# A change to a kernel

A Trainium2 kernel in Tile for eight cores. Each change is traced through the code before it is run; then its result is given, and at the end why.

## The inputs

From the reference program:

~~~python
kernel_name = 'mk_rec_standalone_d1_rec_r8_aebe8f'
_drawn_inputs = setup_float32
def setup_float32(seed: int=0):
    np.random.seed(seed)
    _w = jnp.asarray
    def _rec_inputs():
        import jax
        import jax.numpy as jnp
        _rk = jax.random.key(0)
        r_w_features = jax.random.uniform(jax.random.fold_in(_rk, 1), (1024, 5120), jnp.float32, 0.0, 1)
        r_b_features = jax.random.uniform(jax.random.fold_in(_rk, 2), (1024, 5120), jnp.float32, 0.0, 1)
        r_white_to_move = jax.random.uniform(jax.random.fold_in(_rk, 3), (1024, 1), jnp.float32, 0.0, 0.999707)
        return (r_w_features, r_b_features, r_white_to_move)
    r_w_features, r_b_features, r_white_to_move = _rec_inputs()
    def _L0_rec_setup():
        import jax, jax.numpy as jnp
        import numpy as np
        INPUT_LAYER_SIZE = 5120
        L1, L2, L3 = (256, 32, 32)
        key = jax.random.key(0)
        ks = jax.random.split(key, 12)
        B = 512
        w_features = jax.random.uniform(ks[0], (B, INPUT_LAYER_SIZE), dtype=jnp.float32)
        b_features = jax.random.uniform(ks[1], (B, INPUT_LAYER_SIZE), dtype=jnp.float32)
        white_to_move = jax.random.uniform(ks[2], (B, 1), dtype=jnp.float32)
        s_in = 1.0 / np.sqrt(INPUT_LAYER_SIZE)
        s1 = 1.0 / np.sqrt(2 * L1)
        s2 = 1.0 / np.sqrt(L2)
        s3 = 1.0 / np.sqrt(L3)
        W_in = jax.random.uniform(ks[3], (L1, INPUT_LAYER_SIZE), jnp.float32, -s_in, s_in)
        b_in = jax.random.uniform(ks[4], (L1,), jnp.float32, -s_in, s_in)
        W1 = jax.random.uniform(ks[5], (L2, 2 * L1), jnp.float32, -s1, s1)
        b1 = jax.random.uniform(ks[6], (L2,), jnp.float32, -s1, s1)
        W2 = jax.random.uniform(ks[7], (L3, L2), jnp.float32, -s2, s2)
        b2 = jax.random.uniform(ks[8], (L3,), jnp.float32, -s2, s2)
        W3 = jax.random.uniform(ks[9], (1, L3), jnp.float32, -s3, s3)
        b3 = jax.random.uniform(ks[10], (1,), jnp.float32, -s3, s3)
        return {'w_features': w_features, 'b_features': b_features, 'white_to_move': white_to_move, 'W_in': W_in, 'b_in': b_in, 'W1': W1, 'b1': b1, 'W2': W2, 'b2': b2, 'W3': W3, 'b3': b3}
    _L0_rec_all = _L0_rec_setup()
    _L0_rec_in = {k: v for k, v in _L0_rec_all.items() if k in ('W_in', 'b_in', 'W1', 'b1', 'W2', 'b2', 'W3', 'b3')}
    del _L0_rec_all
    return {'r_w_features': r_w_features, 'r_b_features': r_b_features, 'r_white_to_move': r_white_to_move, 'L0_rec_W_in': _L0_rec_in['W_in'], 'L0_rec_b_in': _L0_rec_in['b_in'], 'L0_rec_W1': _L0_rec_in['W1'], 'L0_rec_b1': _L0_rec_in['b1'], 'L0_rec_W2': _L0_rec_in['W2'], 'L0_rec_b2': _L0_rec_in['b2'], 'L0_rec_W3': _L0_rec_in['W3'], 'L0_rec_b3': _L0_rec_in['b3']}
def setup_float32(seed=0):
    import zlib
    import numpy as np
    out = dict(_drawn_inputs(seed))
    spreads = {}
    factors = {}
    for name, (base, spread) in spreads.items():
        noise = np.random.default_rng([zlib.crc32(name.encode()), seed]).standard_normal(out[name].shape)
        drawn = base * np.exp(spread * noise) if base else spread * noise
        out[name] = jnp.asarray(drawn.astype(out[name].dtype))
    for name, factor in factors.items():
        out[name] = (out[name] * factor).astype(out[name].dtype)
    return out
def setup_inputs():
    return {k: jnp.asarray(v).astype(jnp.bfloat16) for k, v in setup_float32(0).items()}
~~~

## The kernel

This version passes the check below.

~~~python
import concourse.bass as bass
import concourse.tile as tile
from concourse import mybir
from concourse.libnrt import (
    PhysicalAddress,
    get_dma_mask_from_physical,
    logical_to_physical_core_id,
)
from concourse.masks import make_identity
BF = mybir.dt.bfloat16
F32 = mybir.dt.float32
ALU = mybir.AluOpType
AF = mybir.ActivationFunctionType
POOL = mybir.EngineType.Pool
KG = ("core_b", "hbm")
PE = mybir.EngineType.PE
def input_shard_spec():
    return {
        "r_w_features": ("core_a", KG),
        "r_b_features": ("core_a", KG),
        "L0_rec_W_in": (None, KG),
    }
def _peer(arm, rank):
    first = arm.logical - arm.logical % 8
    return logical_to_physical_core_id(first + rank, arm.node_id_4 & 1, trn_type="TRN2")
def _pick(mask, taken, n):
    got = [e for e in range(16) if (mask >> e) & 1 and not (taken >> e) & 1][:n]
    assert len(got) == n
    return sum(1 << e for e in got)
def kernel(tc, ins, outs):
    nc = tc.nc
    feats = (ins["r_w_features"], ins["r_b_features"])
    W = ins["L0_rec_W_in"]
    t = ins["r_white_to_move"]
    out = outs[0]
    NB = 5
    NC = 8
    GROUPS = ((0, 1, 2), (3, 4), (5, 6))
    NG = len(GROUPS)
    QR = 16
    GR = [QR * len(cs) for cs in GROUPS]
    with (
        tc.sbuf_pool(name="sb", bufs=1) as sb,
        tc.psum_pool(name="acc", bufs=3) as acc,
        tc.psum_pool(name="ps", bufs=1) as ps,
        tc.manual_schedule(),
    ):
        def load(dst, src):
            nc.sync.dma_start(out=dst, in_=src.rearrange("r (a k) -> a r k", a=4))
        WN = [sb.tile([128, 1280], BF, name=f"WN{h}") for h in range(2)]
        FN = [[sb.tile([128, 640], BF, name=f"FN{c}_{x}") for x in range(2)] for c in range(NC)]
        WT = [sb.tile([128, NB, 128], F32, name=f"WT{h}") for h in range(2)]
        FT = [sb.tile([128, NB, 128], F32, name=f"FT{c}") for c in range(NC)]
        def load_w(h):
            load(WN[h][:], W[128 * h : 128 * h + 128])
        def load_f(c):
            for x in range(2):
                load(FN[c][x][:], feats[x][64 * c : 64 * c + 64])
        load_w(0)
        load_f(0)
        load_w(1)
        for c in (1, 2, 3, 4, 7, 5, 6):
            load_f(c)
        zer = sb.tile([128, 512], BF, name="zer")
        nc.vector.memset(zer[:], 0.0)
        ones = sb.tile([1, 256], BF, name="ones")
        nc.vector.memset(ones[:], 1.0)
        dump = sb.tile([1, 256], BF, name="dump")
        nc.scalar.activation(out=dump[:], in_=ones[:], func=AF.Copy)
        def warm(n):
            wps = acc.tile([128, 2, 128], F32, name="pa")
            for i in range(n):
                nc.tensor.matmul(wps[:], zer[:, 0:128], zer[:, 0:256], start=True, stop=True)
        warm(20)
        rvL = [sb.tile([128, 8, 128], BF, name=f"rvL{i}") for i in range(2)]
        fin = sb.tile([1, 1024], BF, name="fin")
        h2 = [sb.tile([33, 128], BF, name=f"h2{i}") for i in range(3)]
        h3 = [sb.tile([33, 128], BF, name=f"h3{i}") for i in range(3)]
        for i in range(2):
            nc.scalar.activation(out=rvL[i][:], in_=zer[:].unsqueeze(1).to_broadcast([128, 2, 512]), func=AF.Copy)
        nc.scalar.activation(out=fin[:], in_=zer[0:1].unsqueeze(1).to_broadcast([1, 2, 512]), func=AF.Copy)
        for i in range(3):
            nc.vector.memset(h2[i][:], 1.0)
            nc.vector.memset(h3[i][:], 1.0)
        ident = sb.tile([128, 128], BF, name="ident")
        make_identity(nc, ident[:])
        nident = sb.tile([128, 128], BF, name="nident")
        nc.scalar.activation(out=nident[:], in_=ident[:], func=AF.Copy, scale=-1.0)
        hident = sb.tile([128, 128], BF, name="hident")
        nc.scalar.activation(out=hident[:], in_=ident[:], func=AF.Copy, scale=0.5)
        g = nc.gpsimd
        bin_ = sb.tile([128, 2], BF, name="bin")
        with nc.allow_non_contiguous_dma(reason="256 biases"):
            g.dma_start(out=bin_[:], in_=ins["L0_rec_b_in"][:].rearrange("(h p) -> p h", h=2))
        b4 = sb.tile([128, 2], F32, name="b4")
        pid = g.partition_id()
        half = (pid // 4) * 512
        tN = sb.tile([128, 2], BF, name="tN")
        tNf = sb.tile([128, 2], F32, name="tNf")
        with nc.allow_non_contiguous_dma(reason="64 rows"):
            g.dma_start(
                out=tN[:],
                in_=t[bass.ds(half + 448, 64), :].rearrange("(i u) o -> o i u", u=2).to_broadcast([4, 32, 2]),
            )
        tO = sb.tile([128, 112], BF, name="tO")
        tO2 = sb.tile([128, 32], F32, name="tO2")
        tq = t[bass.ds(half + (pid % 4) * 16, 7 * 64), :].rearrange("(c r) o -> o c r", r=64)
        g.dma_start(out=tO[:].rearrange("p (c i) -> p c i", i=16), in_=tq[:, :, 0:16].to_broadcast([128, 7, 16]))
        brow = sb.tile([1, 256], BF, name="brow")
        g.dma_start(out=brow[:], in_=ins["L0_rec_b_in"][:].unsqueeze(0))
        b1row = sb.tile([1, 32], BF, name="b1row")
        g.dma_start(out=b1row[:], in_=ins["L0_rec_b1"][:].unsqueeze(0))
        W1N = sb.tile([32, 512], BF, name="W1N")
        g.dma_start(out=W1N[:], in_=ins["L0_rec_W1"][:, :])
        W1T = sb.tile([128, 4, 32], BF, name="W1T")
        W2N = sb.tile([32, 32], BF, name="W2N")
        g.dma_start(out=W2N[:], in_=ins["L0_rec_W2"][:, :])
        W2T = sb.tile([33, 32], BF, name="W2T")
        g.dma_start(out=W2T[32:33, :], in_=ins["L0_rec_b2"][:].unsqueeze(0))
        W3T = sb.tile([33, 1], BF, name="W3T")
        with nc.allow_non_contiguous_dma(reason="32 weights"):
            g.dma_start(out=W3T[0:32, :], in_=ins["L0_rec_W3"][:, :].rearrange("o k -> k o"))
        g.dma_start(out=W3T[32:33, :], in_=ins["L0_rec_b3"][:].unsqueeze(0))
        rv = [sb.tile([128, 4, 4 * n], BF, name=f"rv{i}") for i, n in enumerate(GR)]
        def tr_rows(dst, src, n=2):
            nc.vector.transpose(
                out=dst.rearrange("p b (i u) -> p u b i", u=n),
                in_=src.bitcast(F32).rearrange("p (u b j) -> p u b j", u=n, b=NB),
            )
        def tr_w(h):
            tr_rows(WT[h][:], WN[h][:], 4)
        def tr_f(c):
            for x in range(2):
                tr_rows(FT[c][:, :, 64 * x : 64 * x + 64], FN[c][x][:])
        def bf_view(tile_):
            v = tile_[:].rearrange("p b r -> p (b r)").bitcast(BF)
            return v.rearrange("p (b r e) -> p b e r", b=NB, e=2)
        with tc.collective(
            replica_groups=[list(range(8))],
            shared_outs=[v[:] for v in rv] + [v[:] for v in rvL] + [fin[:]],
            sems=NG + 4,
        ) as cc:
            pa = {}
            def mm(c, h):
                if c not in pa:
                    pa[c] = acc.tile([128, 2, 128], F32, name="pa")
                wv, fv = bf_view(WT[h]), bf_view(FT[min(c, 7)])
                n = 128 if c < 7 else 64
                for k in range(2 * NB):
                    b, e = divmod(k, 2)
                    f = fv[:, b, e]
                    if c >= 7:
                        f = f.rearrange("p (x r) -> p x r", x=2)[:, :, 32 * (c - 7) : 32 * (c - 6)]
                    nc.tensor.matmul(pa[c][:, h, 0:n], wv[:, b, e], f, start=(k == 0), stop=(k == 2 * NB - 1))
            def engines(arm, r, dst, n, taken=0):
                return _pick(get_dma_mask_from_physical(_peer(arm, r), _peer(arm, dst)), taken, n)
            def to(arm, dst, mask, src, ap, sem):
                ph = PhysicalAddress.from_phys(_peer(arm, dst))
                return bass.RemoteDMATransfer(
                    dma_engine_mask=mask, srcs=[src], dsts=[bass.Dst(ap, rid=arm.pa.rid, pnc=ph.pnc, write_sem=sem.sem)]
                )
            def send_group(gi, Eg):
                for arm in tc.SwitchCoreId([POOL], n=512):
                    r = arm.logical % 8
                    A, me = divmod(r, 4)
                    taken, tr = 0, []
                    for d in range(4):
                        m = engines(arm, r, 4 * A + d, 4, taken)
                        taken |= m
                        tr.append(to(arm, 4 * A + d, m, Eg[:, d].rearrange("p h x i -> p (h x i)"), rv[gi][:, me], cc.sems[gi]))
                    cc.remote_dma_fused(tr)
            def got_group(gi):
                cc.wait_inc(cc.sems[gi], 16, acquire=[rv[gi][:]])
            ARRIVALS = ((NG, 64), (NG + 1, 64), (NG + 2, 40), (NG + 3, 16))
            def self_signals():
                for arm in tc.SwitchCoreId([POOL], n=512):
                    r = arm.logical % 8
                    if r:
                        me = PhysicalAddress.from_phys(_peer(arm, r)).pnc
                        for i, n in ARRIVALS:
                            while n > 0:
                                k = min(n, 16)
                                cc.remote_sem_update(cc.sems[i], pid=me, routing_id=arm.pa.rid, dma_engine_mask=engines(arm, r, r, k))
                                n -= k
            def send_last(i):
                sem = cc.sems[NG + i]
                for arm in tc.SwitchCoreId([POOL], n=512):
                    r = arm.logical % 8
                    m = engines(arm, r, 0, 8)
                    tr = [to(arm, 0, m, EL[i][:], rvL[i][:, r], sem)]
                    cc.remote_dma_fused(tr)
            def got_last(i):
                cc.wait_inc(cc.sems[NG + i], 64, acquire=[rvL[i][:]])
            def send_y(i, y, chunks):
                n = len(chunks)
                sem = cc.sems[NG + 2 + i]
                for arm in tc.SwitchCoreId([POOL], n=512):
                    r = arm.logical % 8
                    A, me = divmod(r, 4)
                    taken, tr = 0, []
                    for j, c in enumerate(chunks):
                        m = engines(arm, r, 0, 1, taken)
                        taken |= m
                        row = 512 * A + 64 * c + QR * me
                        tr.append(to(arm, 0, m, y[:, QR * j : QR * j + QR], fin[:, row : row + QR], sem))
                    cc.remote_dma_fused(tr)
            def got_y(i, chunks):
                cc.wait_inc(cc.sems[NG + 2 + i], 8 * len(chunks), acquire=[fin[:]])
            E = [sb.tile([128, 4, 2, 2, n], BF, name=f"E{i}") for i, n in enumerate(GR)]
            EL = [sb.tile([128, 128], BF, name=f"EL{i}") for i in range(2)]
            def evac(c, h):
                v = pa[c][:, h]
                gi = [i for i, cs in enumerate(GROUPS) if c in cs][0]
                at = QR * GROUPS[gi].index(c)
                nc.scalar.activation(
                    out=E[gi][:, :, h, :, at : at + QR].rearrange("p q x i -> p x q i"),
                    in_=v.rearrange("p (x q i) -> p x q i", x=2, q=4),
                    func=AF.Identity,
                    bias=b4[:, h : h + 1],
                )
            NR = [GR[0] + GR[1], GR[2], 128]
            S0 = sb.tile([128, 4, NR[0]], F32, name="S0")
            S1 = ps.tile([128, 2, 2, NR[1]], F32, name="S1")
            S2 = ps.tile([128, 4, 2, 2, 32], F32, name="S2")
            s2 = [sb.tile([128, 2, 4 * GR[i]], F32, name=f"s2{i}") for i in range(2)]
            H1 = {2: sb.tile([128, 4, 2, 2, 32], BF, name="h12")}
            Y = [sb.tile([1, NR[i]], BF, name=f"y{i}") for i in range(3)]
            def reduce0(i):
                o = sum(GR[:i])
                eng = (nc.gpsimd, nc.vector)[i]
                eng.tensor_tensor(s2[i][:], rv[i][:, 0:2], rv[i][:, 2:4], ALU.add)
                s2v = s2[i][:].rearrange("p s (x i) -> p s x i", x=4)
                eng.tensor_tensor(S0[:, :, o : o + GR[i]], s2v[:, 0], s2v[:, 1], ALU.add)
            def reduce1():
                for j, wts in enumerate(((ident, nident), (hident, hident))):
                    for x in range(2):
                        for s in range(4):
                            v = rv[2][:, s].rearrange("p (h x i) -> p h x i", h=2, x=2)[:, :, x]
                            nc.tensor.matmul(S1[:, j], wts[x][:], v, start=(x == 0 and s == 0), stop=(x == 1 and s == 3))
            def reduce2(i):
                for A in range(2):
                    for h in range(2):
                        nc.tensor.matmul(
                            S2[:, 2 * h : 2 * h + 2, A, i],
                            brow[:, 128 * h : 128 * h + 128],
                            ones[:, 0:64].rearrange("p (x i) -> p x i", x=2),
                            start=(h == 0),
                            stop=False,
                        )
                    for s in range(4):
                        nc.tensor.matmul(
                            S2[:, :, A, i],
                            ident[:],
                            rvL[i][:, 4 * A + s].rearrange("p (x i) -> p x i", x=4),
                            start=False,
                            stop=(s == 3),
                        )
                nc.vector.tensor_scalar(H1[2][:, :, :, i], S2[:, :, :, i], 0.0, 1.0, ALU.max, ALU.min)
            def mix(i):
                n = NR[i]
                u = sb.tile([128, 2, n], F32, name=f"u{i}")
                a = sb.tile([128, 4, n], BF, name=f"a{i}")
                H1[i] = sb.tile([128, 4, n], BF, name=f"h1{i}")
                if i == 0:
                    Sv = S0[:].rearrange("p (h c) r -> p h c r", c=2)
                    d = sb.tile([128, 2, n], F32, name="d0")
                    nc.vector.tensor_tensor(d[:], Sv[:, :, 0], Sv[:, :, 1], ALU.subtract)
                    nc.vector.tensor_tensor(u[:], d[:], tO[:, 0:n].unsqueeze(1).to_broadcast([128, 2, n]), ALU.mult)
                    nc.vector.tensor_tensor(a[:, 0:2], Sv[:, :, 1], u[:], ALU.add)
                    nc.vector.tensor_tensor(a[:, 2:4], Sv[:, :, 0], u[:], ALU.subtract)
                else:
                    nc.vector.tensor_tensor(u[:], S1[:, 0], tO2[:].unsqueeze(1).to_broadcast([128, 2, n]), ALU.mult)
                    nc.vector.tensor_tensor(a[:, 0:2], S1[:, 1], u[:], ALU.add)
                    nc.vector.tensor_tensor(a[:, 2:4], S1[:, 1], u[:], ALU.subtract)
                nc.vector.tensor_scalar(H1[i][:], a[:], 0.0, 1.0, ALU.max, ALU.min)
            def l1(i):
                n = NR[i]
                p1 = PL[i][0][:, 0:n]
                nc.tensor.matmul(p1, b1row[:], ones[:, 0:n], start=True, stop=False)
                for m in range(4):
                    k = 2 * (m % 2) + m // 2 if i == 2 else m
                    v = H1[i][:, k].rearrange("p a i r -> p (a i r)") if i == 2 else H1[i][:, k]
                    nc.tensor.matmul(p1, W1T[:, m], v, start=False, stop=(m == 3))
                nc.vector.tensor_scalar(h2[i][0:32, 0:n], p1, 0.0, 1.0, ALU.max, ALU.min)
            def l2(i):
                n = NR[i]
                p2 = PL[i][1][:, 0:n]
                nc.tensor.matmul(p2, W2T[:], h2[i][:, 0:n], start=True, stop=True)
                nc.vector.tensor_scalar(h3[i][0:32, 0:n], p2, 0.0, 1.0, ALU.max, ALU.min)
            def l3(i):
                n = NR[i]
                p3 = PL[i][2][0:1, 0:n]
                nc.tensor.matmul(p3, W3T[:], h3[i][:, 0:n], start=True, stop=True)
                nc.vector.tensor_copy(Y[i][:], p3)
            d7 = sb.tile([128, 640], BF, name="d7")
            p7 = sb.tile([128, 640], BF, name="p7")
            X7 = [sb.tile([128, 640], BF, name=f"X7{x}") for x in range(2)]
            PLL = [ps.tile([32, 3, 128], F32, name=f"PL{i}") for i in range(3)]
            PL = [[p[:, j] for j in range(3)] for p in PLL]
            nc.scalar.activation(out=b4[:], in_=bin_[:], func=AF.Copy, scale=0.25)
            nc.scalar.activation(out=tNf[:], in_=tN[:], func=AF.Copy)
            def chunk(c):
                for h in range(2):
                    mm(c, h)
                if c >= 7:
                    nc.scalar.activation(out=EL[c - 7][:].rearrange("p (h r) -> p h r", h=2), in_=pa[c][:, :, 0:64], func=AF.Copy)
                    return
                for h in range(2):
                    evac(c, h)
            self_signals()
            tr_w(0)
            tr_f(0)
            tr_w(1)
            chunk(0)
            for c in (1, 2):
                tr_f(c)
                chunk(c)
            send_group(0, E[0])
            for c in (3, 4):
                tr_f(c)
                chunk(c)
            send_group(1, E[1])
            got_group(0)
            nc.vector.tensor_tensor(d7[:], FN[7][0][:], FN[7][1][:], ALU.subtract)
            for u in range(2):
                k = slice(320 * u, 320 * u + 320)
                nc.scalar.activation(out=p7[:, k], in_=d7[:, k], func=AF.Copy, scale=tNf[:, u : u + 1])
            tr_f(5)
            nc.vector.tensor_tensor(X7[0][:], FN[7][1][:], p7[:], ALU.add)
            nc.vector.tensor_tensor(X7[1][:], FN[7][0][:], p7[:], ALU.subtract)
            tr_f(6)
            for x in range(2):
                tr_rows(FT[7][:, :, 64 * x : 64 * x + 64], X7[x][:])
            nc.vector.tensor_scalar(tO2[:], tO[:, 80:112], 0.5, None, ALU.subtract)
            reduce0(0)
            chunk(5)
            chunk(6)
            send_group(2, E[2])
            chunk(7)
            send_last(0)
            chunk(8)
            send_last(1)
            got_group(1)
            reduce0(1)
            for a in range(4):
                nc.vector.transpose(out=W1T[32 * a : 32 * a + 32], in_=W1N[:].rearrange("o (m a j) -> o a m j", m=4, a=4)[:, a])
            nc.vector.transpose(out=W2T[0:32, :], in_=W2N[:])
            got_group(2)
            got_last(0)
            got_last(1)
            mix(0)
            warm(8)
            reduce1()
            l1(0)
            reduce2(0)
            l2(0)
            mix(1)
            l1(1)
            reduce2(1)
            l3(0)
            l2(1)
            l1(2)
            send_y(0, Y[0], GROUPS[0] + GROUPS[1])
            l3(1)
            l2(2)
            send_y(1, Y[1], GROUPS[2])
            got_y(0, GROUPS[0] + GROUPS[1])
            got_y(1, GROUPS[2])
            l3(2)
            o3 = out[:, :].rearrange("(a r) o -> o a r", a=2)
            nc.sync.dma_start(out=o3[:, :, 448:512], in_=Y[2][:].rearrange("p (a r) -> p a r", a=2))
        nc.scalar.dma_start(out=o3[:, :, 0:448], in_=fin[:].rearrange("p (a r) -> p a r", a=2)[:, :, 0:448])
~~~

## The check

Each version is built for the chip and then run in the instruction-level simulator with its race detector on. The run must end, and the outputs must be finite and agree with the reference within bounds. A version can fail by a data race, a semaphore race, a deadlock, NaN or inf, wrong values, a read of memory that it has not written, or a refusal by the build. The simulator fills memory that was never written with NaN and refuses most reads of bytes that still belong to an earlier tile. Tile gives a tile its slot at its first write; tiles of one tag take their slots in the order in which the code first writes them, while other ready work may be reordered; a deadlock over slots is found when the kernel is built.

## Change 1, to the kernel above

~~~diff
--- before.py
+++ after.py
@@ -82,6 +82,8 @@
         for i in range(3):
             nc.vector.memset(h2[i][:], 1.0)
             nc.vector.memset(h3[i][:], 1.0)
+        nil = sb.tile([128, 96], BF, name="nil")
+        nc.vector.memset(nil[:], 0.0)
         ident = sb.tile([128, 128], BF, name="ident")
         make_identity(nc, ident[:])
         nident = sb.tile([128, 128], BF, name="nident")
@@ -137,7 +139,7 @@
             return v.rearrange("p (b r e) -> p b e r", b=NB, e=2)
         with tc.collective(
             replica_groups=[list(range(8))],
-            shared_outs=[v[:] for v in rv] + [v[:] for v in rvL] + [fin[:]],
+            shared_outs=[v[:] for v in rv] + [v[:] for v in rvL] + [fin[:], nil[:]],
             sems=NG + 4,
         ) as cc:
             pa = {}
@@ -171,17 +173,19 @@
                     cc.remote_dma_fused(tr)
             def got_group(gi):
                 cc.wait_inc(cc.sems[gi], 16, acquire=[rv[gi][:]])
-            ARRIVALS = ((NG, 64), (NG + 1, 64), (NG + 2, 40), (NG + 3, 16))
             def self_signals():
+                la, lb, y0, y1 = cc.sems[NG : NG + 4]
                 for arm in tc.SwitchCoreId([POOL], n=512):
                     r = arm.logical % 8
                     if r:
                         me = PhysicalAddress.from_phys(_peer(arm, r)).pnc
-                        for i, n in ARRIVALS:
-                            while n > 0:
-                                k = min(n, 16)
-                                cc.remote_sem_update(cc.sems[i], pid=me, routing_id=arm.pa.rid, dma_engine_mask=engines(arm, r, r, k))
-                                n -= k
+                        for k, (n, sems) in enumerate(((16, (la, lb, y0, y1)), (16, (la, lb, y0)), (8, (la, lb, y0)), (8, (la, lb)), (16, (la, lb)))):
+                            m = engines(arm, r, r, n)
+                            tell = [bass.Dst(rid=arm.pa.rid, pnc=me, write_sem=s.sem) for s in sems]
+                            first = bass.Dst(nil[:, 16 * k + 16 : 16 * k + 32], rid=arm.pa.rid, pnc=me, write_sem=sems[0].sem)
+                            cc.remote_dma_fused(
+                                [bass.RemoteDMATransfer(dma_engine_mask=m, srcs=[nil[:, 0:16]], dsts=[first], tell=tell[1:])]
+                            )
             def send_last(i):
                 sem = cc.sems[NG + i]
                 for arm in tc.SwitchCoreId([POOL], n=512):
@@ -316,15 +320,16 @@
                 tr_f(c)
                 chunk(c)
             send_group(0, E[0])
-            for c in (3, 4):
-                tr_f(c)
-                chunk(c)
-            send_group(1, E[1])
-            got_group(0)
+            tr_f(3)
+            chunk(3)
+            tr_f(4)
             nc.vector.tensor_tensor(d7[:], FN[7][0][:], FN[7][1][:], ALU.subtract)
             for u in range(2):
                 k = slice(320 * u, 320 * u + 320)
                 nc.scalar.activation(out=p7[:, k], in_=d7[:, k], func=AF.Copy, scale=tNf[:, u : u + 1])
+            chunk(4)
+            send_group(1, E[1])
+            got_group(0)
             tr_f(5)
             nc.vector.tensor_tensor(X7[0][:], FN[7][1][:], p7[:], ALU.add)
             nc.vector.tensor_tensor(X7[1][:], FN[7][0][:], p7[:], ALU.subtract)
~~~

### Trace

1. The hunks, in order.
   - A new SBUF tile `nil` [128, 96] BF is zeroed by VectorE.
   - `shared_outs` gains `nil[:]`.
   - `ARRIVALS` goes. `self_signals` now issues five one-transfer `cc.remote_dma_fused` calls per nonzero rank, each from `nil[:, 0:16]` into a 16-column slice of `nil`, signalling sems NG..NG+3 through `write_sem` and `tell`.
   - The d7 subtract (VectorE) and the two p7 activations (ScalarE) move ahead of `chunk(4)`, `send_group(1, E[1])` and `got_group(0)`.

2. Space and legality of `nil`. It takes 96 * 2 = 192 bytes per partition, which is small growth. `nc.vector.memset(nil[:], 0.0)` is an ordinary SBUF write of the whole tile. The memset stands before `tc.collective`, and no later engine instruction writes `nil`.

3. Does every arrival total still match its wait? NG is 3, so `cc.sems[NG : NG + 4]` is sems 3, 4, 5, 6, and `sems=NG + 4` allocates 7. The loop trips:
   - k=0, n=16: la, lb, y0, y1 reach 16, 16, 16, 16.
   - k=1, n=16: 32, 32, 32, 16.
   - k=2, n=8: 40, 40, 40, 16.
   - k=3, n=8: 48, 48, 40, 16.
   - k=4, n=16: 64, 64, 40, 16.

   The waits are `cc.wait_inc(cc.sems[NG + i], 64, ...)` twice, and `8 * len(chunks)` with 5 and 2 chunks, that is 40 and 16. The removed table was also 64, 64, 40, 16. All four agree.

4. Does a DMA on n engines count n? In `send_last`, eight ranks each use 8 engines towards rank 0, and the wait is for 64. In `send_group`, four senders with 4 engines each make 16. So the count is one per engine of the mask. The Trainium skill's DMA page likewise has each participating engine's last descriptor post a strongly ordered +1. The first semaphore is therefore right. The printed lines do not show how `tell` expands. Read as the same one count per engine on each further semaphore, it gives the totals of step 3; nothing printed contradicts that reading.

5. Can a semaphore be met by the wrong increments? On rank 0 the branch `if r:` skips the self signals, so 64 comes only from the eight `send_last` transfers, and 40 and 16 from `send_y`. On ranks 1 to 7 nobody sends to those sems, because `to(arm, 0, ...)` targets rank 0 only; only the five self transfers count. Each wait takes the entire total, so no subset in flight can satisfy it early.

6. Do the five transfers overlap? Destinations are `nil[:, 16 * k + 16 : 16 * k + 32]`: 16:32 for k=0, 48:64 for k=2, 80:96 for k=4. The last ends exactly at 96. The source is always 0:16, so no write touches what another transfer reads or writes, whatever order the engines finish in. Both sides are [128, 16]. Masks come from `engines(arm, r, r, n)` with n of 16 or 8; the removed code also drew 16 from that same mask, so `_pick`'s assert holds.

7. Is the source written before it is read, and are the destination writes ordered after the memset? The transfer reads `nil[:, 0:16]`, which the memset wrote as part of the whole tile, so the read dependency makes Pool wait for that memset. It is a single instruction, so the same wait covers columns 16:96. A self transfer is already used with `to` when d equals me in `send_group`, so addressing the own core is possible.

8. `nil` is never in an `acquire` list. Is some later access unordered with the remote writes? The only readers of `nil` are the five sources, in columns never rewritten. No later tile takes those bytes: the pool has `bufs=1` and distinct names. Every transfer signals la, and every rank waits for la at 64 in `got_last(0)`, so by the end all five writes have landed. Rank 0 has no such write. No conflicting pair is left.

9. The d7 move. VectorE order is now tr_f(3), tr_f(4), d7, then tr_f(5). d7 needs `FN[7]`, loaded in sync order 1, 2, 3, 4, 7, 5, 6, with no wait on compute. p7 on ScalarE needs d7 and `tNf`; the `tNf` activation precedes `self_signals()` in program order and its load is a Pool DMA that waits on nothing later. p7 slices 0:320 and 320:640 cover all 640 columns before X7 reads them.

10. Could the move close a cycle? ScalarE order is now evac(3), p7, evac(4). `chunk(4)` on TensorE needs FT[4] and an `acc` slot. The allocations before it run warm, pa[0], pa[1], pa[2], pa[3]; with three slots pa[4] takes pa[1]'s, whose evacuations precede p7. evac(4) behind p7 waits for FN[7], which comes from HBM and depends on no evacuation. `send_group(1)` follows, and `got_group(0)` needs only peers' `send_group(0)`, issued earlier on every core. No loop is formed. The first-write order of `pa` tiles is unchanged.

11. Did the move drop a guard? `got_group(0)` acquires `rv[0]` only, and its first reader, `reduce0(0)`, is still below it. d7, p7 and tNf do not depend on it. No other printed line uses `ARRIVALS`.

12. Weighing. Values are untouched: the arithmetic is the same and `nil` holds zeros nobody uses. The riskiest new access is the self write into `nil` carrying four semaphores; the slice `16 * k + 16 : 16 * k + 32` and the totals 64, 64, 40, 16 close it. What remains is the builder's treatment of `tell` and of a shared output never acquired, which no printed line decides. The forecast is a pass.

Verdict before the run: it passes the check (chance of passing: 80 in 100).

### Result

The version passed the check.

## Why change 1 passed

A near version failed with a data race:

~~~text
concourse.bass_interp.WorkerRaceCondition: Worker process crashed during simulation: 6 (exit code 1), 8 (exit code 1)
Worker 6 raised bass_rust.RaceCondition: Multi-core race on nil_196: prior op issued by core 5, current op issued by core 5 (detected on core 5)
[cut]
~~~

From that version to this one:

~~~diff
--- before.py
+++ after.py
@@ -83,5 +83,5 @@
             nc.vector.memset(h2[i][:], 1.0)
             nc.vector.memset(h3[i][:], 1.0)
-        nil = sb.tile([128, 32], BF, name="nil")
+        nil = sb.tile([128, 96], BF, name="nil")
         nc.vector.memset(nil[:], 0.0)
         ident = sb.tile([128, 128], BF, name="ident")
@@ -180,8 +180,8 @@
                     if r:
                         me = PhysicalAddress.from_phys(_peer(arm, r)).pnc
-                        for n, sems in ((16, (la, lb, y0, y1)), (16, (la, lb, y0)), (8, (la, lb, y0)), (8, (la, lb)), (16, (la, lb))):
+                        for k, (n, sems) in enumerate(((16, (la, lb, y0, y1)), (16, (la, lb, y0)), (8, (la, lb, y0)), (8, (la, lb)), (16, (la, lb)))):
                             m = engines(arm, r, r, n)
                             tell = [bass.Dst(rid=arm.pa.rid, pnc=me, write_sem=s.sem) for s in sems]
-                            first = bass.Dst(nil[:, 16:32], rid=arm.pa.rid, pnc=me, write_sem=sems[0].sem)
+                            first = bass.Dst(nil[:, 16 * k + 16 : 16 * k + 32], rid=arm.pa.rid, pnc=me, write_sem=sems[0].sem)
                             cc.remote_dma_fused(
                                 [bass.RemoteDMATransfer(dma_engine_mask=m, srcs=[nil[:, 0:16]], dsts=[first], tell=tell[1:])]
~~~

The new risk is five remote writes into one local tile with nothing ordering one after another. `self_signals` issues five `cc.remote_dma_fused` calls in a row per nonzero rank, and the kernel writes no wait between them. What keeps them apart is the destination `nil[:, 16 * k + 16 : 16 * k + 32]`: 16:32, 32:48, 48:64, 64:80 and 80:96 for k = 0 to 4, inside the [128, 96] tile and clear of the common source `nil[:, 0:16]`.

The near version sent all five to `nil[:, 16:32]` of a [128, 32] tile. Its message names `nil_196`, with the prior and the current op both issued by core 5 and detected on core 5. The two versions differ only in these destinations and in the tile's width, so the race is between two of these self writes to the same bytes; the message does not name which two. Equal data, all zeros, did not excuse it.

The rule comes from the message, and the Trainium skill's DMA page supports it: nothing orders DMAs across the 16 engines, and issue order does not order completed writes.

The counts also hold: la and lb get 16+16+8+8+16 = 64, y0 gets 16+16+8 = 40, y1 gets 16, matching the removed `ARRIVALS`. The d7 and p7 move needs nothing from `got_group(0)`, which only declares a coming count and holds no engine.

On a chip. No chip run of this version is shown, and a pass in the simulator leaves that open.

The trace in hindsight. The forecast was right. Step 6 decided it, by disjoint destination columns and a source never rewritten; it printed three of the five slices, and the other two, 32:48 and 64:80, are disjoint as well.

One step has false words. Step 8 says "every rank waits for la at 64 in `got_last(0)`": that call only declares the count, later accesses of `rvL[0]` wait for it, and the kernel's end waits for every announced count. Step 10 holds: with three slots the order warm, pa[0], pa[1], pa[2], pa[3], pa[4] takes slots 0, 1, 2, 0, 1, 2, so pa[4] does take pa[1]'s, whose evacuations precede p7.

Step 4 rested on an unprinted expansion of `tell`; the pass settles that doubt for the simulator.

To carry over. When signal-only updates become small data transfers into a scratch tile, check that transfers with no wait between them write disjoint bytes, even when they carry the same values, and then recount each semaphore.
